# A change to a kernel

A Trainium2 kernel in Tile for eight cores. Each change is traced through the code before it is run; then its result is given, and at the end why.

## The inputs

From the reference program:

~~~python
kernel_name = 'mk_seq_preln_d2_jaxref_r4_e1b466'
~~~

The reference program's inputs, by name, type and shape, before any split over the cores:

~~~text
L0_attn_x: bfloat16 [1, 2048, 512]
L0_attn_W_xproj: bfloat16 [96, 512]
L0_attn_W_dt: bfloat16 [512, 64]
L0_attn_b_dt: bfloat16 [512]
L0_attn_A_log: bfloat16 [512, 16]
L0_attn_D_param: bfloat16 [512]
L0_ffn_SU_ug: bfloat16 [512]
L0_ffn_SU_dp: bfloat16 [2048]
L0_ffn_Wscale_ug: bfloat16 [4096]
L0_ffn_Wscale_dp: bfloat16 [512]
L0_ffn_W_up: bfloat16 [2048, 512]
L0_ffn_W_gate: bfloat16 [2048, 512]
L0_ffn_W_down: bfloat16 [512, 2048]
L1_attn_W_in: bfloat16 [2048, 512]
L1_attn_conv_w: bfloat16 [1024, 1024]
L1_attn_W_x: bfloat16 [160, 1024]
L1_attn_W_dt: bfloat16 [1024, 128]
L1_attn_b_dt: bfloat16 [1024]
L1_attn_D: bfloat16 [1024]
L1_attn_W_out: bfloat16 [512, 1024]
L1_ffn_gate_w: bfloat16 [64, 512]
L1_ffn_wg: bfloat16 [64, 512, 192]
L1_ffn_wu: bfloat16 [64, 512, 192]
L1_ffn_wd: bfloat16 [64, 192, 512]
~~~

## The kernel

This version passes the check below. Lines that stand in the diff are not repeated here, as marked.

~~~python
import numpy as np
import concourse.bass as bass
import concourse.tile as tile
from concourse import mybir
dt = mybir.dt
F16, BF, F32, U32 = dt.float16, dt.bfloat16, dt.float32, dt.uint32
A = mybir.ActivationFunctionType
O = mybir.AluOpType
AX = mybir.AxisListType
G = [list(range(8))]
T = 2048
PARTS = ((0, 1024), (1024, 1024))
ALL8 = ("core_a", "core_b", "hbm")
def input_shard_spec():
    return {
        "L0_attn_A_log": (ALL8, None),
        "L0_ffn_W_up": (ALL8, None),
        "L0_ffn_W_gate": (ALL8, None),
        "L0_ffn_W_down": (ALL8, None),
        "L0_ffn_Wscale_dp": (ALL8,),
        "L1_attn_conv_w": (ALL8, None),
        "L1_attn_D": (ALL8,),
        "L1_attn_W_out": (ALL8, None),
        "L1_ffn_wg": (ALL8, None, None),
        "L1_ffn_wu": (ALL8, None, None),
        "L1_ffn_wd": (ALL8, None, None),
    }
def hadamard(n):
    h = np.ones((1, 1), np.float32)
    while h.shape[0] < n:
        h = np.block([[h, h], [h, -h]])
    return h
def subs_of(la):
    out, o = [], 0
    while o < la:
        n = min(128, la - o)
        out.append((o, n))
        o += n
    return out
def kernel(tc, ins, outs):
    build(tc, ins, outs)
def build(tc, ins, outs, stop=None):
    nc = tc.nc
    out = outs[0]
    PE, ACT, DVE, POOL, SP = nc.tensor, nc.scalar, nc.vector, nc.gpsimd, nc.sync
    nparts = len(PARTS)
    las = [n // 8 for _, n in PARTS]
    psubs = [subs_of(la) for la in las]
    TL = [(h, s, off, n) for h in range(nparts) for s, (off, n) in enumerate(psubs[h])]
    cols, pieces = {}, []
    def add_const(name, arr):
        a = np.zeros((128, arr.shape[1]), np.float32)
        a[: arr.shape[0]] = arr
        o = sum(p.shape[1] for p in pieces)
        cols[name] = (o, arr.shape[1])
        pieces.append(a)
    eye = np.eye(128, dtype=np.float32)
    add_const("I", eye)
    add_const("fold", np.concatenate([np.eye(64), np.eye(64)], 0).astype(np.float32))
    add_const("zero", np.zeros((128, 128), np.float32))
    H = hadamard(128)
    add_const("H", H)
    add_const("Hn", -H)
    for h in range(nparts):
        for s, (off, n) in enumerate(psubs[h]):
            u = (np.arange(n)[:, None] + off <= np.arange(las[h])[None, :]).astype(np.float32)
            add_const(f"U{h}_{s}", u)
    sel = np.zeros((8, 8 * 128), np.float32)
# ... lines 69 to 74 stand in the diff
    c16_d = nc.inline_tensor(cdat.astype(np.float16), name="c16")
    cbf_d = nc.inline_tensor(bdat.astype(ml_dtypes.bfloat16), name="cbf")
# ... lines 77 to 83 stand in the diff
        tc.tile_pool(name="cst", bufs=1) as cst,
        tc.tile_pool(name="wts", bufs=1) as wts,
# ... lines 86 to 101 stand in the diff
        ACT.dma_start(out=c32[:], in_=c32_d[:, :])
        cbf = cst.tile([128, 256], BF, name="cbfs")
        ACT.dma_start(out=cbf[:], in_=cbf_d[:, :])
        c16 = cst.tile([128, cdat.shape[1]], F16, name="c16s")
        ACT.dma_start(out=c16[:], in_=c16_d[:, :])
        def C(name):
            o, w = cols[name]
            return c16[:, o : o + w]
        Ibf = cbf[:, 0:128]
        IIbf = cbf[:64, 128:256]
        iota_s, iota_h, nhalf = c32[:, 0:1], c32[:, 1:2], c32[:, 2:3]
        wxn = raw.tile([96, 512], BF, name="wxn")
        SP.dma_start(out=wxn[:], in_=ins["L0_attn_W_xproj"][:, :])
        wdn = raw.tile([64, 8, 64], BF, name="wdn")
        SP.dma_start(out=wdn[:], in_=ins["L0_attn_W_dt"].rearrange("(s c) r -> c s r", s=8))
        wdT = wts.tile([65, 8, 2, 64], BF, name="wdT")
        for d in range(2):
            ACT.dma_start(out=wdT[64:65, :, d, :], in_=ins["L0_attn_b_dt"].rearrange("(o s c) -> o s c", o=1, s=8))
        alog = raw.tile([128, 8], BF, name="alog")
        for d in range(2):
            ACT.dma_start(out=alog[64 * d : 64 * d + 64, :], in_=ins["L0_attn_A_log"][:, 8 * d : 8 * d + 8])
        Drow = cst.tile([128, 512], BF, name="Drow")
        ACT.dma_start(out=Drow[:], in_=ins["L0_attn_D_param"].rearrange("(o c) -> o c", o=1).broadcast_to([128, 512]))
        Acoef = cst.tile([128, 8], F32, name="Acoef")
        ACT.activation(Acoef[:], alog[:], A.Exp)
        DVE.tensor_scalar(Acoef[:], Acoef[:], -1.0, None, O.mult)
        wxT = wts.tile([64, 8, 96], BF, name="wxT")
        pt = ptp.tile([64, 8, 96], BF, name="tp")
        for s in range(8):
            PE.transpose(pt[:, s, :], wxn[:, 64 * s : 64 * s + 64], Ibf[:96, :96])
        DVE.tensor_copy(wxT[:], pt[:])
        for q in range(2):
            pm = pmm.tile([64, 4, 128], F32, name="mm")
            for s in range(4):
                PE.matmul(pm[:, s, :], lhsT=wdn[:, 4 * q + s, :], rhs=IIbf, start=True, stop=True)
            DVE.tensor_copy(wdT[:64, 4 * q : 4 * q + 4, :, :].rearrange("r s d c -> r s (d c)"), pm[:])
        def layernorm(x_ap, out_ap, n):
            st = sm.tile([128, 6], F32, name="bst")
            DVE.bn_stats(st[:n], x_ap)
            mv = sm.tile([128, 2], F32, name="bmv")
            DVE.bn_aggr(mv[:n], st[:n])
            ve = sm.tile([128, 1], F32, name="bve")
            DVE.tensor_scalar(ve[:n], mv[:n, 1:2], 1e-5, None, O.add)
            rs = sm.tile([128, 1], F32, name="brs")
# ... lines 146 to 179 stand in the diff
            dr = acp.tile([65, la], F16, name=f"dr{h}")
            DVE.memset(dr[64:65, :], 1.0)
# ... lines 182 to 188 stand in the diff
                gg = min(g, 8 - b0)
                pd = pmm.tile([128, g, la], F32, name="mm")
# ... lines 191 to 210 stand in the diff
        SP.dma_start(out=vec[20:21, :], in_=ins["L1_attn_D"].rearrange("(o p) -> o p", o=1))
        SP.dma_start(out=vec[21:23, :], in_=ins["L0_ffn_Wscale_ug"][bass.ds(pid * 256, 256)].rearrange("(k p) -> k p", p=128))
        SP.dma_start(out=vec[23:25, :], in_=ins["L0_ffn_Wscale_ug"][bass.ds(pid * 256 + 2048, 256)].rearrange("(k p) -> k p", p=128))
        wsd = raw.tile([64, 1], BF, name="wsd")
        SP.dma_start(out=wsd[:], in_=ins["L0_ffn_Wscale_dp"].rearrange("(p o) -> p o", o=1))
        wsd32 = raw.tile([64, 1], F32, name="wsd32")
        DVE.tensor_copy(wsd32[:], wsd[:])
        ugn = raw.tile([128, 4, 512], BF, name="ugn", tag="r4", bufs=3)
        SP.dma_start(out=ugn[:, 0:2, :], in_=ins["L0_ffn_W_up"].rearrange("(m p) k -> p m k", p=128))
        SP.dma_start(out=ugn[:, 2:4, :], in_=ins["L0_ffn_W_gate"].rearrange("(m p) k -> p m k", p=128))
        dnn = raw.tile([64, 2048], BF, name="dnn", tag="r4", bufs=3)
        SP.dma_start(out=dnn[:], in_=ins["L0_ffn_W_down"][:, :])
        cvn = raw.tile([128, 1024], BF, name="cvn", tag="r2", bufs=4)
        SP.dma_start(out=cvn[:], in_=ins["L1_attn_conv_w"][:, :])
        wzn = raw.tile([128, 512], BF, name="wzn")
        SP.dma_start(out=wzn[:], in_=ins["L1_attn_W_in"][bass.ds(pid * 128 + 1024, 128), :])
        won = raw.tile([64, 1024], BF, name="won", tag="r2", bufs=4)
        SP.dma_start(out=won[:], in_=ins["L1_attn_W_out"][:, :])
        wix = raw.tile([128, 8, 512], BF, name="wix")
        SP.dma_start(out=wix[:], in_=ins["L1_attn_W_in"][0:1024, :].rearrange("(k p) f -> p k f", p=128))
        gwn = raw.tile([64, 512], BF, name="gwn")
        SP.dma_start(out=gwn[:], in_=ins["L1_ffn_gate_w"][:, :])
        pt = ptp.tile([128, 25], BF, name="tp")
        PE.transpose(pt[:], vec[:], Ibf[:25, :25])
        vT = cst.tile([128, 25], F32, name="vT")
        DVE.tensor_copy(vT[:], pt[:])
        DVE.tensor_scalar(vT[:, 16:20], vT[:, 16:20], float(1.0 / np.sqrt(512.0)), None, O.mult)
        DVE.tensor_scalar(vT[:, 0:16], vT[:, 0:16], float(1.0 / np.sqrt(2048.0)), None, O.mult)
        H4, H16 = hadamard(4), hadamard(16)
        ugs = raw.tile([128, 4, 512], F16, name="ugs", tag="r4", bufs=3)
        for m in range(4):
            ACT.activation(ugs[:, m, :], ugn[:, m, :], A.Copy, scale=vT[:, 21 + m : 22 + m])
        ugT = raw.tile([128, 4, 512], F16, name="ugT", tag="r4", bufs=3)
        for k in range(4):
            pt = ptp.tile([128, 512], F16, name="tp")
# ... lines 246 to 263 stand in the diff
        pt = ptp.tile([128, 16, 64], F16, name="tp")
# ... lines 265 to 271 stand in the diff
                k = 8 * q + b
# ... lines 273 to 280 stand in the diff
        pt = ptp.tile([128, 8, 128], F16, name="tp")
# ... lines 282 to 309 stand in the diff
            PE.transpose(pt[:, k, :], gwn[:, 128 * k : 128 * k + 128], Ibf[:64, :64])
        ACT.copy(gwT[:], pt[:])
        raw_cm.__exit__(None, None, None)
# ... lines 313 to 357 stand in the diff
                    DVE.tensor_copy(carry[:, j : j + 1], hs[:, tn - 1 : tn])
                hc = scp.tile([128, tn], F16, name="hc")
                DVE.tensor_tensor(hc[:], hs[:], ct[:], O.mult)
# ... lines 361 to 382 stand in the diff
            def to_T(src_tiles, name):
                dst = wk.tile([128, 4, la], F16, name=name)
                for s, (off, n) in enumerate(subs):
                    pt = ptp.tile([128, 4, 128], F16, name="tp")
                    for k in range(4):
                        PE.transpose(pt[:, k, :n], src_tiles[s][:n, 128 * k : 128 * k + 128], C("I")[:n, :n])
                    DVE.tensor_copy(dst[:, :, off : off + n], pt[:, :, :n])
                return dst
            def gated(nm, lg, lu, hTt, dst):
                for m0 in range(0, nm, mper):
                    mm = min(mper, nm - m0)
                    pg = pmm.tile([128, mper, la], F32, name="mm")
                    pu = pmm.tile([128, mper, la], F32, name="mm")
                    for m in range(mm):
                        for k in range(4):
                            PE.matmul(pg[:, m, :], lhsT=lg(m0 + m, k), rhs=hTt[:, k, :], start=k == 0, stop=k == 3)
                    for m in range(mm):
                        for k in range(4):
                            PE.matmul(pu[:, m, :], lhsT=lu(m0 + m, k), rhs=hTt[:, k, :], start=k == 0, stop=k == 3)
                    sg = wk.tile([128, mper, la], F16, name="sg")
                    ACT.activation(sg[:, :mm], pg[:, :mm], A.Silu)
                    DVE.tensor_tensor(dst[:, m0 : m0 + mm, :], sg[:, :mm], pu[:, :mm], O.mult)
            x1 = []
            h2 = []
            for s, (off, n) in enumerate(subs):
                t = xr[h, s]
                DVE.tensor_tensor(t[:n].rearrange("p (R c) -> p R c", R=8), xr[h, s][:n].rearrange("p (R c) -> p R c", R=8), yall[h][:n, :, s, :], O.add)
                x1.append(t)
                t2 = wk.tile([128, 512], F16, name="hn")
                layernorm(t[:n], t2[:n], n)
                h2.append(t2)
            h2T = to_T(h2, "hTn")
            aT = acp.tile([128, 16, la], F16, name=f"aT{h}", tag=f"snd{h}")
            gated(16, lambda m, k: WG[:, m // 2, k, 128 * (m % 2) : 128 * (m % 2) + 128], lambda m, k: WU[:, m // 2, k, 128 * (m % 2) : 128 * (m % 2) + 128], h2T, aT)
            x2, h3 = [], []
            for s, (off, n) in enumerate(subs):
                pm = pmm.tile([128, 8, 64], F32, name="mm")
                for k in range(16):
                    PE.matmul(pm[:n], lhsT=aT[:, k, off : off + n], rhs=WD[:, :, k, :], start=k == 0, stop=k == 15)
                t = x1[s]
                DVE.tensor_tensor(t[:n], x1[s][:n], pm[:n].rearrange("p a c -> p (a c)"), O.add)
                x2.append(t)
                t2 = wk.tile([128, 512], F16, name="hn")
                layernorm(t[:n], t2[:n], n)
                h3.append(t2)
            h3T = to_T(h3, "hTn")
            aT3 = acp.tile([128, 8, la], F16, name=f"aT3{h}", tag=f"hT{h}")
            gated(8, lambda m, k: WZ[:, m, k, :], lambda m, k: WF[:, m, k, :], h3T, aT3)
            h4 = []
            for s, (off, n) in enumerate(subs):
                pm = pmm.tile([128, 8, 64], F32, name="mm")
                for k in range(8):
                    PE.matmul(pm[:n], lhsT=aT3[:, k, off : off + n], rhs=WO[:, :, k, :], start=k == 0, stop=k == 7)
                t = x2[s]
                DVE.tensor_tensor(t[:n], x2[s][:n], pm[:n].rearrange("p a c -> p (a c)"), O.add)
                x3[h, s] = t
# ... lines 439 to 453 stand in the diff
                plg = pmm.tile([128, 64], F32, name="mm")
                for k in range(4):
                    PE.matmul(plg[:n], lhsT=h4T[:, k, off : off + n], rhs=gwT[:, k, :], start=k == 0, stop=k == 3)
                lg = sm.tile([128, 64], F32, name="lg")
                DVE.tensor_copy(lg[:n], plg[:n])
                m8 = sm.tile([128, 8], F32, name="m8")
                DVE.max(m8[:n], lg[:n])
                mask = sm.tile([128, 64], F16, name="mask")
                DVE.tensor_scalar(mask[:n], lg[:n], m8[:n, 7:8], None, O.is_ge)
                PE.matmul(pcl[:], lhsT=mask[:n], rhs=C(f"U{h}_{s}")[:n], start=s == 0, stop=s == len(subs) - 1)
                ng_ = sm.tile([128, 1], F32, name="ng")
                DVE.tensor_scalar(ng_[:n], m8[:n, 0:1], -1.0, None, O.mult)
                pe_ = sm.tile([128, 64], F32, name="pe_")
                ACT.activation(pe_[:n], lg[:n], A.Exp, bias=ng_[:n, 0:1])
                ssum = sm.tile([128, 1], F32, name="ssum")
                DVE.scalar_tensor_tensor(pe_[:n], pe_[:n], 1.0, mask[:n], O.mult, O.mult, accum_out=ssum[:n])
                rsum = sm.tile([128, 1], F32, name="rsum")
                DVE.reciprocal(rsum[:n], ssum[:n])
                DVE.tensor_scalar(h4[s][:n, 512:576], pe_[:n], rsum[:n, 0:1], None, O.mult)
                coll(htab[t0 : t0 + tn, :].rearrange("(R i) f -> R i f", R=8)[:, off : off + n, :], h4[s][:n], stream=f"h{h}{s}", repeat="R p f -> S R p f")
            cls = sm.tile([64, la], F16, name="cls")
            DVE.tensor_copy(cls[:], pcl[:])
# ... lines 476 to 485 stand in the diff
        for h, (t0, tn) in enumerate(PARTS):
            la = las[h]
            tot = sm.tile([8, 8], F32, name="tot")
            DVE.tensor_copy(tot[:], cl[h][:, :, la - 1])
            inc = acp.tile([8, 8], F32, name=f"incl{h}")
            DVE.tensor_tensor_scan(inc[:], c32[:8, 4:12], tot[:], 0.0 if h == 0 else prev[:, 7:8], O.mult, O.add)
            prev = inc
            exc = sm.tile([8, 8], F32, name="exc")
            DVE.tensor_tensor(exc[:], inc[:], tot[:], O.subtract)
            cg = cl[h]
            DVE.tensor_tensor(cg[:], cl[h][:], exc[:].unsqueeze(2).broadcast_to([8, 8, la]), O.add)
            cgf = cg[:].rearrange("e R f -> e (R f)")
            for c0 in range(0, tn, 512):
                w = min(512, tn - c0)
                for e in range(8):
                    pc = pmm.tile([128, 512], F32, name="mm")
                    o_, _w = cols["sel"]
                    PE.matmul(pc[:, :w], lhsT=c16[:8, o_ + e * 128 : o_ + e * 128 + 128], rhs=cgf[:, c0 : c0 + w], start=True, stop=True)
                    junk = late.tile([128, 512], BF, name="junk", bufs=1)
                    if e % 2 == 0:
                        DVE.tensor_scalar(junk[:, :w], pc[:, :w], iota_s, 0.0, O.is_le, O.add, accum_out=cnt[:, e, ci : ci + 1])
                    else:
                        junk2 = late.tile([128, 512], BF, name="junk2", bufs=1)
                        ACT.activation(junk2[:, :w], pc[:, :w], A.Sign, bias=iota_h, scale=-1.0, accum_out=cnt[:, e, ci : ci + 1])
                ci += 1
        idf = acp.tile([128, 8], F32, name="idf")
        DVE.reduce_sum(idf[:], cnt[:], AX.X)
        DVE.tensor_scalar(idf[:, 1::2], idf[:, 1::2], 0.5, T / 2.0, O.mult, O.add)
        inv = acp.tile([128, 8], F32, name="inv")
        DVE.tensor_scalar(inv[:], idf[:], float(T), iota_s, O.is_ge, O.mult)
# ... lines 516 to 522 stand in the diff
            DVE.scalar_tensor_tensor(wj[:], xg[:, 512:576], 1.0, eoh[:, e, :], O.mult, O.mult, accum_out=ws[:])
# ... lines 524 to 530 stand in the diff
            for w_, p_ in ((0, pg), (1, pu)):
                for i in range(2):
                    for k in range(4):
                        PE.matmul(p_[:, i, :], lhsT=wgu[:, w_, e, k, 96 * i : 96 * i + 96], rhs=xgT[:, k, :], start=k == 0, stop=k == 3)
            sg = late.tile([96, 2, 128], BF, name="sge")
            ACT.activation(sg[:], pg[:], A.Silu)
            ae = late.tile([96, 2, 128], BF, name="ae")
            DVE.tensor_tensor(ae[:], sg[:], pu[:], O.mult)
# ... lines 539 to 559 stand in the diff
~~~

## The check

Each version is built for the chip and then run in the instruction-level simulator with its race detector on. The run must end, and the outputs must be finite and agree with the reference within bounds. A version can fail by a data race, a semaphore race, a deadlock, NaN or inf, wrong values, a read of memory that it has not written, or a refusal by the build. The simulator fills memory that was never written with NaN and refuses most reads of bytes that still belong to an earlier tile. Tile gives a tile its slot at its first write; tiles of one tag take their slots in the order in which the code first writes them, while other ready work may be reordered; a deadlock over slots is found when the kernel is built.

## Change 1, to the kernel above

~~~diff
--- before.py
+++ after.py
@@ -69,6 +69,12 @@
     for e in range(8):
         sel[e, e * 128 : (e + 1) * 128] = 1
     add_const("sel", sel)
+    selb = np.zeros((32, 16 * 128), np.float32)
+    for j in range(8):
+        for d in range(2):
+            selb[8 * d + j, j * 128 + 64 * d : j * 128 + 64 * d + 64] = 1
+            selb[16 + 8 * d + j, (8 + j) * 128 + 64 * d : (8 + j) * 128 + 64 * d + 64] = 1
+    add_const("selb", selb)
     cdat = np.concatenate(pieces, 1)
     import ml_dtypes
     bdat = np.concatenate([eye, np.concatenate([np.eye(64), np.zeros((64, 64))], 0), np.concatenate([np.eye(64), np.zeros((64, 64))], 0)], 1)
@@ -77,7 +83,6 @@
     sv = np.arange(128, dtype=np.float32)[:, None]
     c32_d = nc.inline_tensor(np.concatenate([sv, sv + 0.5, np.full((128, 1), -0.5, np.float32), np.full((128, 1), 1.0, np.float32)] + [np.ones((128, 8), np.float32)], 1).astype(np.float32), name="c32")
     e64_d = nc.inline_tensor(np.eye(64, dtype=np.float16), name="e64")
-    bcd = [nc.dram_tensor(f"bcd{h}", [32, n], F16) for h, (_, n) in enumerate(PARTS)]
     htab = nc.dram_tensor("htab", [T + 128, 576], F16)
     ytab = [nc.dram_tensor(f"ytab{i}", [T + 128, 512], BF) for i in range(2)]
     with (
@@ -86,16 +91,19 @@
         tc.tile_pool(name="act", bufs=1) as acp,
         tc.tile_pool(name="small", bufs=4) as sm,
         tc.tile_pool(name="wk", bufs=2) as wk,
-        tc.tile_pool(name="pmm", bufs=4, space=bass.MemoryType.PSUM) as pmm,
+        tc.tile_pool(name="pmm", bufs=3, space=bass.MemoryType.PSUM) as pmm,
+        tc.tile_pool(name="pbc", bufs=2, space=bass.MemoryType.PSUM) as pbc,
         tc.tile_pool(name="ptp", bufs=2, space=bass.MemoryType.PSUM) as ptp,
         tc.tile_pool(name="py", bufs=1, space=bass.MemoryType.PSUM) as pyp,
     ):
         pid = nc.sync.partition_id()
+        stg_cm = tc.tile_pool(name="stg", bufs=1, side="right")
+        stg = stg_cm.__enter__()
         raw_cm = tc.tile_pool(name="raw", bufs=1, side="right")
         raw = raw_cm.__enter__()
         xt = {}
         for h, s, off, n in TL:
-            t = acp.tile([128, 512], BF, name=f"xt{h}_{s}")
+            t = acp.tile([128, 512], BF, name=f"xt{h}_{s}", tag=f"xt{h}_{s}")
             SP.dma_start(out=t[:n], in_=ins["L0_attn_x"][0, bass.ds(PARTS[h][0] + off + pid * las[h], n), :])
             xt[h, s] = t
         c32 = cst.tile([128, 12], F32, name="c32s")
@@ -146,34 +154,36 @@
             POOL.tensor_tensor(rs[:n], ve[:n], nhalf[:n], O.pow)
             DVE.tensor_scalar(out_ap, x_ap, mv[:n, 0:1], rs[:n, 0:1], O.subtract, O.mult)
         ncoll = [0]
+        nbig = [0]
+        def big(name):
+            nbig[0] += 1
+            return wts.tile([128, 8, 512], BF, name=name, tag=("WG", "WU", "WD", "WZ", "WF", "WO")[nbig[0] % 6])
+        def multi(items, stream):
+            with tc.collective(replica_groups=G, shared_outs=[i[0] for i in items], sems=1, stream=stream) as cc:
+                inc = 0
+                for dst, src, kind, pat in items:
+                    inc += cc.remote_dma_broadcast_einops(dst, src, remote_sem=cc.sems[0], **{kind: pat})
+                cc.wait_inc(cc.sems[0], inc, acquire=[i[0] for i in items])
         def coll(dst, src, stream=None, repeat=None, rearrange=None):
-            ncoll[0] += 1
-            with tc.collective(replica_groups=G, shared_outs=[dst], sems=1, stream=stream) as cc:
-                inc = cc.remote_dma_broadcast_einops(dst, src, remote_sem=cc.sems[0], repeat=repeat, rearrange=rearrange)
-                cc.wait_inc(cc.sems[0], inc, acquire=[dst])
+            multi([(dst, src, "repeat", repeat) if repeat else (dst, src, "rearrange", rearrange)], stream)
+        hooks = {}
         h1 = {}
-        for h, s, off, n in TL:
-            t = acp.tile([128, 512], F16, name=f"h1_{h}_{s}")
-            layernorm(xt[h, s][:n], t[:n], n)
-            h1[h, s] = t
         xr = {}
-        hT = []
-        snd = []
-        bcs = []
-        for h in range(nparts):
+        rcv, bcg = [], []
+        for h, (t0, tn) in enumerate(PARTS):
             la = las[h]
             ht = acp.tile([128, 8, la], F16, name=f"ht{h}", tag=f"hT{h}")
             for s, (off, n) in enumerate(psubs[h]):
-                hd = wk.tile([128, 8, 2, 64], F16, name="hdup")
-                src = h1[h, s][:n].rearrange("p (s c) -> p s c", s=8)
-                for d in range(2):
-                    DVE.tensor_copy(hd[:n, :, d, :], src)
+                t = acp.tile([128, 512], F16, name=f"h1_{h}_{s}", tag=f"h1_{h}_{s}")
+                layernorm(xt[h, s][:n], t[:n], n)
+                h1[h, s] = t
+                hd = raw.tile([128, 8, 2, 64], F16, name="hdup", bufs=2)
+                DVE.tensor_copy(hd[:n], t[:n].rearrange("p (s c) -> p s c", s=8).unsqueeze(2).broadcast_to([n, 8, 2, 64]))
                 for q in range(2):
                     pt = ptp.tile([128, 4, 128], F16, name="tp")
                     for b in range(4):
                         PE.transpose(pt[:, b, :n], hd[:n, 4 * q + b, :, :].rearrange("p d c -> p (d c)"), C("I")[:n, :n])
                     ACT.copy(ht[:, 4 * q : 4 * q + 4, off : off + n], pt[:, :, :n])
-            hT.append(ht)
             px = pmm.tile([96, la], F32, name="mm")
             for b in range(8):
                 PE.matmul(px[:], lhsT=wxT[:, b, :], rhs=ht[:64, b, :], start=b == 0, stop=b == 7)
@@ -182,7 +192,6 @@
             DVE.tensor_copy(dr[:64, :], px[:64, :])
             bc_s = acp.tile([96, la], F16, name=f"bcs{h}")
             DVE.tensor_copy(bc_s[64:96, :], px[64:96, :])
-            bcs.append(bc_s)
             sd = acp.tile([128, 8, 2, la], F16, name=f"sn{h}", tag=f"snd{h}")
             g = max(1, 512 // la)
             for b0 in range(0, 8, g):
@@ -191,20 +200,19 @@
                 for b in range(gg):
                     PE.matmul(pd[:, b, :], lhsT=wdT[:, b0 + b, :, :].rearrange("r d c -> r (d c)"), rhs=dr[:], start=True, stop=True)
                 ACT.activation(sd[:, b0 : b0 + gg, 0, :], pd[:, :gg, :], A.Softplus)
-            DVE.tensor_tensor(sd[:, :, 1, :], sd[:, :, 0, :], ht[:], O.mult)
-            snd.append(sd)
-        rcv = []
-        for h, (t0, tn) in enumerate(PARTS):
-            la = las[h]
-            coll(bcd[h][:, :].rearrange("n (R f) -> n R f", R=8), bcs[h][64:96, :], stream=f"bc{h}", repeat="R n f -> S n R f")
+                DVE.tensor_tensor(sd[:, b0 : b0 + gg, 1, :], sd[:, b0 : b0 + gg, 0, :], ht[:, b0 : b0 + gg, :], O.mult)
+            bg = acp.tile([32, 8, la], F16, name=f"bcg{h}")
+            bcg.append(bg)
             rc = acp.tile([128, 2, 8, la], F16, name=f"rcv{h}")
-            coll(rc[:], snd[h][:], stream=f"dx{h}", rearrange="R p S k f -> S p k R f")
+            multi([(bg[:], bc_s[64:96, :], "repeat", "R n f -> S n R f"), (rc[:], sd[:], "rearrange", "R p S k f -> S p k R f")], stream=f"dx{h}")
             rcv.append(rc)
-        for h, s, off, n in TL:
-            t = acp.tile([128, 512], F32, name=f"xr{h}_{s}")
-            POOL.tensor_tensor(t[:n], h1[h, s][:n], Drow[:n], O.mult)
-            POOL.tensor_tensor(t[:n], t[:n], xt[h, s][:n], O.add)
-            xr[h, s] = t
+        def make_xr():
+            for h, s, off, n in TL:
+                t = acp.tile([128, 512], F32, name=f"xr{h}_{s}")
+                POOL.tensor_tensor(t[:n], h1[h, s][:n], Drow[:n], O.mult)
+                POOL.tensor_tensor(t[:n], t[:n], xt[h, s][:n], O.add)
+                xr[h, s] = t
+        hooks[0, 5] = [make_xr]
         vec = raw.tile([25, 128], BF, name="vec")
         SP.dma_start(out=vec[0:16, :], in_=ins["L0_ffn_SU_dp"].rearrange("(k p) -> k p", p=128))
         SP.dma_start(out=vec[16:20, :], in_=ins["L0_ffn_SU_ug"].rearrange("(k p) -> k p", p=128))
@@ -246,18 +254,18 @@
             for m in range(4):
                 PE.transpose(pt[:, 128 * m : 128 * m + 128], ugs[:, m, 128 * k : 128 * k + 128], C("I"))
             ACT.copy(ugT[:, k, :], pt[:])
-        wu_s = raw.tile([128, 4, 256], F16, name="wu_s")
-        wg_s = raw.tile([128, 4, 256], F16, name="wg_s")
+        wu_s = stg.tile([128, 4, 256], F16, name="wu_s")
+        wg_s = stg.tile([128, 4, 256], F16, name="wg_s")
         for k in range(4):
             pm = pmm.tile([128, 512], F32, name="mm")
             for kk in range(4):
                 PE.matmul(pm[:], lhsT=C("H") if H4[k, kk] > 0 else C("Hn"), rhs=ugT[:, kk, :], start=kk == 0, stop=kk == 3)
             ACT.activation(wu_s[:, k, :], pm[:, 0:256], A.Copy, scale=vT[:, 16 + k : 17 + k])
             ACT.activation(wg_s[:, k, :], pm[:, 256:512], A.Copy, scale=vT[:, 16 + k : 17 + k])
-        WU = wts.tile([128, 8, 4, 256], F16, name="WU")
-        WG = wts.tile([128, 8, 4, 256], F16, name="WG")
-        coll(WG[:], wg_s[:], stream="wg", repeat="R p k f -> S p R k f")
-        coll(WU[:], wu_s[:], stream="wu", repeat="R p k f -> S p R k f")
+        WU = wts.tile([128, 8, 4, 256], F16, name="WU", tag="WU")
+        WG = wts.tile([128, 8, 4, 256], F16, name="WG", tag="WG")
+        rpt = "R p k f -> S p R k f"
+        hooks[0, 1] = [lambda: multi([(WG[:], wg_s[:], "repeat", rpt), (WU[:], wu_s[:], "repeat", rpt)], "wgu")]
         dns = raw.tile([64, 2048], F16, name="dns", tag="r4", bufs=3)
         ACT.activation(dns[:], dnn[:], A.Copy, scale=wsd32[:, 0:1])
         dnT = raw.tile([128, 16, 64], F16, name="dnT", tag="r2", bufs=4)
@@ -265,7 +273,7 @@
         for k in range(16):
             PE.transpose(pt[:, k, :], dns[:, 128 * k : 128 * k + 128], C("I")[:64, :64])
         ACT.copy(dnT[:], pt[:])
-        wd_s = raw.tile([128, 16, 64], F16, name="wd_s")
+        wd_s = stg.tile([128, 16, 64], F16, name="wd_s")
         for q in range(2):
             pm = pmm.tile([128, 8, 64], F32, name="mm")
             for b in range(8):
@@ -273,8 +281,8 @@
                 for kk in range(16):
                     PE.matmul(pm[:, b, :], lhsT=C("H") if H16[k, kk] > 0 else C("Hn"), rhs=dnT[:, kk, :], start=kk == 0, stop=kk == 15)
             DVE.tensor_tensor(wd_s[:, 8 * q : 8 * q + 8, :], pm[:], vT[:, 8 * q : 8 * q + 8].unsqueeze(2).broadcast_to([128, 8, 64]), O.mult)
-        WD = wts.tile([128, 8, 16, 64], F16, name="WD")
-        coll(WD[:], wd_s[:], stream="wd", repeat="R p k f -> S p R k f")
+        WD = wts.tile([128, 8, 16, 64], F16, name="WD", tag="WD")
+        hooks[0, 4] = [lambda: coll(WD[:], wd_s[:], stream="wd", repeat=rpt)]
         cvs = raw.tile([128, 1024], F16, name="cvs", tag="r2", bufs=4)
         ACT.activation(cvs[:], cvn[:], A.Copy, scale=vT[:, 20:21])
         cvT = raw.tile([128, 8, 128], F16, name="cvT", tag="r2", bufs=4)
@@ -282,28 +290,26 @@
         for k in range(8):
             PE.transpose(pt[:, k, :], cvs[:, 128 * k : 128 * k + 128], C("I"))
         ACT.copy(cvT[:], pt[:])
-        wf_s = raw.tile([128, 4, 128], F16, name="wf_s")
+        wf_s = stg.tile([128, 4, 128], F16, name="wf_s")
         pm = pmm.tile([128, 4, 128], F32, name="mm")
         for i in range(4):
             for k in range(8):
                 PE.matmul(pm[:, i, :], lhsT=wix[:, k, 128 * i : 128 * i + 128], rhs=cvT[:, k, :], start=k == 0, stop=k == 7)
         ACT.copy(wf_s[:], pm[:])
-        wz_s = raw.tile([128, 4, 128], F16, name="wz_s")
+        wz_s = stg.tile([128, 4, 128], F16, name="wz_s")
         pt = ptp.tile([128, 4, 128], BF, name="tp")
         for k in range(4):
             PE.transpose(pt[:, k, :], wzn[:, 128 * k : 128 * k + 128], Ibf)
         ACT.copy(wz_s[:], pt[:])
-        wo_s = raw.tile([128, 8, 64], F16, name="wo_s")
+        wo_s = stg.tile([128, 8, 64], F16, name="wo_s")
         pt = ptp.tile([128, 8, 64], BF, name="tp")
         for k in range(8):
             PE.transpose(pt[:, k, :], won[:, 128 * k : 128 * k + 128], Ibf[:64, :64])
         ACT.copy(wo_s[:], pt[:])
-        WF = wts.tile([128, 8, 4, 128], F16, name="WF")
-        WZ = wts.tile([128, 8, 4, 128], F16, name="WZ")
-        WO = wts.tile([128, 8, 8, 64], F16, name="WO")
-        coll(WZ[:], wz_s[:], stream="wz", repeat="R p k f -> S p R k f")
-        coll(WF[:], wf_s[:], stream="wf", repeat="R p k f -> S p R k f")
-        coll(WO[:], wo_s[:], stream="wo", repeat="R p k f -> S p R k f")
+        WF = wts.tile([128, 8, 4, 128], F16, name="WF", tag="WF")
+        WZ = wts.tile([128, 8, 4, 128], F16, name="WZ", tag="WZ")
+        WO = wts.tile([128, 8, 8, 64], F16, name="WO", tag="WO")
+        hooks[1, 0] = [lambda: multi([(WZ[:], wz_s[:], "repeat", rpt), (WF[:], wf_s[:], "repeat", rpt), (WO[:], wo_s[:], "repeat", rpt)], "wl1")]
         gwT = wts.tile([128, 4, 64], F16, name="gwT")
         pt = ptp.tile([128, 4, 64], BF, name="tp")
         for k in range(4):
@@ -313,45 +319,58 @@
         moe_cm = tc.tile_pool(name="moe", bufs=1, side="right", reuse_waits="tile")
         moe = moe_cm.__enter__()
         wgu = moe.tile([128, 2, 8, 4, 192], BF, name="wgu")
-        SP.dma_start(out=wgu[:, 0], in_=ins["L1_ffn_wg"].rearrange("e (k p) i -> p e k i", p=128))
-        SP.dma_start(out=wgu[:, 1], in_=ins["L1_ffn_wu"].rearrange("e (k p) i -> p e k i", p=128))
         wdm = moe.tile([96, 8, 2, 512], BF, name="wdm")
-        SP.dma_start(out=wdm[:], in_=ins["L1_ffn_wd"].rearrange("e (j p) h -> p e j h", p=96))
+        gated_loads = {}
+        lst = []
+        for e0 in (0, 4):
+            for w_, nm in enumerate(("wg", "wu")):
+                d_ = wgu[:, w_, e0 : e0 + 4]
+                lst.append((wgu[0:1, w_, e0, 0, 0:1], d_, ins[f"L1_ffn_{nm}"][e0 : e0 + 4].rearrange("e (k p) i -> p e k i", p=128)))
+            lst.append((wdm[0:1, e0, 0, 0:1], wdm[:, e0 : e0 + 4], ins["L1_ffn_wd"][e0 : e0 + 4].rearrange("e (j p) h -> p e j h", p=96)))
+        for i, l in enumerate(lst):
+            gated_loads[nparts - 1, i] = [l]
         eoh = cst.tile([128, 8, 64], F16, name="eoh")
         SP.dma_start(out=eoh[:], in_=e64_d[bass.ds(pid * 8, 8), :].rearrange("(o e) c -> o e c", o=1).broadcast_to([128, 8, 64]))
         zt = cst.tile([128, 576], F16, name="zt")
-        DVE.memset(zt[:], 0.0)
+        POOL.memset(zt[:], 0.0)
         SP.dma_start(out=htab[T : T + 128, :], in_=zt[:])
-        ztb = cst.tile([128, 512], BF, name="ztb")
-        DVE.memset(ztb[:], 0.0)
+        ztb = zt[:, 0:512].bitcast(BF)
         for i in range(2):
-            SP.dma_start(out=ytab[i][:, :].rearrange("(a p) f -> p a f", p=128), in_=ztb[:].unsqueeze(1).broadcast_to([128, 17, 512]))
+            gated_loads.setdefault((nparts - 1, 6 + i), []).append((ztb[0:1, 0:1], ytab[i][:, :].rearrange("(a p) f -> p a f", p=128), ztb.unsqueeze(1).broadcast_to([128, 17, 512])))
         scp_cm = tc.tile_pool(name="scan", bufs=2)
         scp = scp_cm.__enter__()
         bcp_cm = tc.tile_pool(name="bc", bufs=2)
         bcp = bcp_cm.__enter__()
         yall = {}
         carry = acp.tile([128, 8], F32, name="carry")
-        for h, (t0, tn) in enumerate(PARTS):
+        osb = cols["selb"][0]
+        def scan_part(h):
+            t0, tn = PARTS[h]
             la = las[h]
             ns = len(psubs[h])
             delta = rcv[h][:, 0].rearrange("p R f -> p (R f)")
             dx = rcv[h][:, 1].rearrange("p R f -> p (R f)")
+            bgf = bcg[h][:].rearrange("n R f -> n (R f)")
             ng = 8 * ns
-            py = pyp.tile([128, 16, 64], F32, name="py")
+            py = pyp.tile([128, 8 * ns, 64], F32, name="py")
             for q in range((ng + 7) // 8):
                 PE.matmul(py[:, 8 * q : 8 * q + 8, :].rearrange("p a c -> p (a c)"), lhsT=C("zero"), rhs=c16[:, 0:512], start=True, stop=False, skip_group_check=True)
             for j in range(8):
+                dA = scp.tile([128, tn], F16, name="dA")
+                ACT.activation(dA[:], delta, A.Exp, scale=Acoef[:, j : j + 1])
                 bt = bcp.tile([128, tn], F16, name="bt")
                 ct = bcp.tile([128, tn], F16, name="ct")
-                for d in range(2):
-                    SP.dma_start(out=bt[64 * d : 64 * d + 64, :], in_=bcd[h][8 * d + j : 8 * d + j + 1, :].broadcast_to([64, tn]))
-                for d in range(2):
-                    SP.dma_start(out=ct[64 * d : 64 * d + 64, :], in_=bcd[h][16 + 8 * d + j : 16 + 8 * d + j + 1, :].broadcast_to([64, tn]))
-                dA = scp.tile([128, tn], F16, name="dA")
-                ACT.activation(dA[:], delta, A.Exp, scale=Acoef[:, j : j + 1])
+                for q, dst in ((j, bt), (8 + j, ct)):
+                    for c0 in range(0, tn, 512):
+                        w = min(512, tn - c0)
+                        pb = pbc.tile([128, 512], F32, name="pb")
+                        PE.matmul(pb[:, :w], lhsT=c16[:32, osb + 128 * q : osb + 128 * q + 128], rhs=bgf[:, c0 : c0 + w], start=True, stop=True)
+                        ACT.copy(dst[:, c0 : c0 + w], pb[:, :w])
                 dBx = scp.tile([128, tn], F16, name="dBx")
-                POOL.tensor_tensor(dBx[:], dx, bt[:], O.mult)
+                mul = POOL.tensor_tensor(dBx[:], dx, bt[:], O.mult)
+                with tc.issue_after(mul.ins):
+                    for fn in hooks.get((h, j), ()):
+                        fn()
                 hs = scp.tile([128, tn], F16, name="hs")
                 DVE.tensor_tensor_scan(hs[:], dA[:], dBx[:], 0.0 if h == 0 else carry[:, j : j + 1], O.mult, O.add)
                 if h + 1 < nparts:
@@ -361,22 +380,22 @@
                 for b in range(8):
                     for s, (off, n) in enumerate(psubs[h]):
                         PE.matmul(py[:n, b * ns + s, :], lhsT=hc[:, b * la + off : b * la + off + n], rhs=C("fold"), start=False, stop=j == 7, skip_group_check=True)
-            ys = acp.tile([128, 8, ns, 64], F16, name=f"ys{h}")
+                for w_, dst_, src_ in gated_loads.get((h, j), ()):
+                    POOL.tensor_scalar(w_, dBx[0:1, 0:1], 0.0, None, O.mult)
+                    SP.dma_start(out=dst_, in_=src_)
+            ys = acp.tile([128, 8, ns, 64], F16, name=f"ys{h}", tag=f"h1_{h}_0" if ns == 1 else f"ys{h}")
             for s, (off, n) in enumerate(psubs[h]):
                 if n < 128:
                     DVE.memset(ys[:], 0.0)
             for s, (off, n) in enumerate(psubs[h]):
                 ACT.copy(ys[:n, :, s, :], py[:n, :ng, :].rearrange("p (b s) c -> p b s c", s=ns)[:, :, s, :])
-            yr = acp.tile([128, 8, ns, 64], F16, name=f"yr{h}")
+            yr = acp.tile([128, 8, ns, 64], F16, name=f"yr{h}", tag=f"xt{h}_0" if ns == 1 else f"yr{h}")
             coll(yr[:], ys[:], stream=f"y{h}", rearrange="R p S s c -> S p R s c")
             yall[h] = yr
-        bcp_cm.__exit__(None, None, None)
-        scp_cm.__exit__(None, None, None)
-        late_cm = tc.tile_pool(name="late", bufs=2, reuse_waits="tile")
-        late = late_cm.__enter__()
         x3 = {}
         cl = {}
-        for h, (t0, tn) in enumerate(PARTS):
+        def ffn_part(h):
+            t0, tn = PARTS[h]
             la = las[h]
             subs = psubs[h]
             mper = max(1, 512 // la)
@@ -439,15 +458,6 @@
                 hx = acp.tile([128, 576], F16, name=f"hx{h}_{s}")
                 layernorm(t[:n], hx[:n, 0:512], n)
                 h4.append(hx)
-            if stop in ("x1", "x2", "x3"):
-                src = {"x1": x1, "x2": x2}.get(stop) or [x3[h, s] for s in range(len(subs))]
-                for s, (off, n) in enumerate(subs):
-                    ob = late.tile([128, 512], BF, name="ob", bufs=1)
-                    DVE.tensor_copy(ob[:n], src[s][:n])
-                    og = late.tile([128, 8, 512], BF, name="og8", tag="big")
-                    coll(og[:n], ob[:n], stream=f"o{h}{s}", repeat="R p f -> S p R f")
-                    SP.dma_start(out=out[0, t0 : t0 + tn, :].rearrange("(R i) f -> i R f", R=8)[off : off + n], in_=og[:n])
-                continue
             h4T = to_T(h4, "hTn")
             pcl = pmm.tile([64, la], F32, name="mm")
             for s, (off, n) in enumerate(subs):
@@ -476,10 +486,15 @@
             cr = acp.tile([8, 8, la], F16, name=f"cr{h}")
             coll(cr[:], cls[:], stream=f"c{h}", rearrange="R (S e) f -> S e R f")
             cl[h] = cr
-        if stop in ("x1", "x2", "x3"):
-            late_cm.__exit__(None, None, None)
-            moe_cm.__exit__(None, None, None)
-            return
+        for h in range(nparts):
+            scan_part(h)
+            if h + 1 < nparts:
+                ffn_part(h)
+        bcp_cm.__exit__(None, None, None)
+        scp_cm.__exit__(None, None, None)
+        late_cm = tc.tile_pool(name="late", bufs=2, reuse_waits="tile")
+        late = late_cm.__enter__()
+        ffn_part(nparts - 1)
         nch_tot = sum((tn + 511) // 512 for _, tn in PARTS)
         cnt = acp.tile([128, 8, nch_tot], F32, name="cnt")
         ci = 0
@@ -516,7 +531,7 @@
         idu = acp.tile([128, 8], U32, name="idu")
         DVE.tensor_tensor(idu[:], idf[:], inv[:], O.add)
         for e in range(8):
-            xg = late.tile([128, 576], F16, name="xg")
+            xg = late.tile([128, 576], F16, name="xg", bufs=4)
             POOL.indirect_dma_start(out=xg[:], out_offset=None, in_=htab[:, :], in_offset=bass.IndirectOffsetOnAxis(ap=idu[:, e : e + 1], axis=0))
             wj = sm.tile([128, 64], F32, name="wj")
             ws = sm.tile([128, 1], F32, name="ws")
@@ -524,7 +539,7 @@
             pt = ptp.tile([128, 4, 128], F16, name="tp")
             for k in range(4):
                 PE.transpose(pt[:, k, :], xg[:, 128 * k : 128 * k + 128], C("I"))
-            xgT = late.tile([128, 4, 128], F16, name="xgT")
+            xgT = late.tile([128, 4, 128], F16, name="xgT", bufs=3)
             DVE.tensor_copy(xgT[:], pt[:])
             pg = pmm.tile([96, 2, 128], F32, name="mm")
             pu = pmm.tile([96, 2, 128], F32, name="mm")
@@ -539,21 +554,22 @@
             po = pmm.tile([128, 512], F32, name="mm")
             for i in range(2):
                 PE.matmul(po[:], lhsT=ae[:, i, :], rhs=wdm[:, e, i, :], start=i == 0, stop=i == 1)
-            oe = late.tile([128, 512], BF, name="oe")
+            oe = late.tile([128, 512], BF, name="oe", bufs=3)
             ACT.activation(oe[:], po[:], A.Copy, scale=ws[:, 0:1])
             POOL.indirect_dma_start(out=ytab[e % 2][:, :], out_offset=bass.IndirectOffsetOnAxis(ap=idu[:, e : e + 1], axis=0), in_=oe[:], in_offset=None, compute_op=O.add)
         for h, s, off, n in TL:
             t0, tn = PARTS[h]
             po = pmm.tile([128, 512], F32, name="mm")
             for i in range(2):
-                yr = late.tile([128, 8, 512], BF, name="yr8", tag="big")
+                yr = big("yr8")
                 coll(yr[:n], ytab[i][t0 : t0 + tn, :].rearrange("(S i) f -> S i f", S=8)[:, off : off + n, :], stream=f"r{h}{s}{i}", rearrange="R S i f -> S i R f")
                 for r in range(8):
                     PE.matmul(po[:n], lhsT=Ibf[:n, :n], rhs=yr[:n, r, :], start=i == 0 and r == 0, stop=i == 1 and r == 7)
             ob = late.tile([128, 512], BF, name="ob", bufs=1)
             DVE.tensor_tensor(ob[:n], po[:n], x3[h, s][:n], O.add)
-            og = late.tile([128, 8, 512], BF, name="og8", tag="big")
+            og = big("og8")
             coll(og[:n], ob[:n], stream=f"o{h}{s}", repeat="R p f -> S p R f")
             SP.dma_start(out=out[0, t0 : t0 + tn, :].rearrange("(R i) f -> i R f", R=8)[off : off + n], in_=og[:n])
         late_cm.__exit__(None, None, None)
         moe_cm.__exit__(None, None, None)
+        stg_cm.__exit__(None, None, None)
~~~

### Trace

1. The diff, hunk by hunk.
 - `selb`, 32 x 2048, joins c16. The DRAM tensors `bcd` go.
 - PSUM: `pmm` 4 to 3, new `pbc` with 2, `py` from 16 to `8 * ns` blocks of 64 columns.
 - A right-hand pool `stg` opens below `raw`.
 - `big`, `multi`, `coll`: one semaphore over several broadcasts; late 8 KiB tiles take weight tags.
 - Preparation loop merged; `hdup` moves to `raw`; `bcg{h}` replaces `bcd`.
 - `make_xr` and the weight collectives become hooks at (h, j). The six slices move to `stg`.
 - wgu, wdm and ytab loads sit behind small POOL writes; `ztb` is a bitcast of `zt`.
 - bt and ct come from one-hot matmuls. `ys`, `yr` share tags with h1, xt.
 - The loops become `scan_part` and `ffn_part`; the `stop` code goes; `late` opens later, with larger bufs and no "big" tag.

2. PSUM banks. With la = 128, `py` is 8*64*4 = 2048 bytes, one bank. The pools need 3 + 2 + 2 + 1 = 8 banks, the eight the Trainium skill gives in its PSUM page. The widest `mm` tile is [128, 4, 128] F32, 2048 bytes. Is three `mm` slots enough? `gated` holds pg and pu; the router holds plg, then pcl; an expert holds pg, pu, po, and the next pg reuses a slot whose readers precede it. The zeroing matmul runs q = 0 only and covers all of `py`. Closed.

3. One-hot rows. For j = 0, bt uses q = 0: rows 0 and 8 feed columns 0–63 and 64–127, the former `8 * d + j`. For j = 7, ct uses q = 15: rows 23 and 31, the former `16 + 8 * d + j`. Row count 32 matches `c16[:32, ...]` and bgf, both starting at partition 0. `ACT.copy` evacuates PSUM to F16 in two 512-column pieces that fill 1024. Each sum has one nonzero term, so no value changes.

4. Who writes bcg? `multi` sends `bc_s[64:96, :]`, written by the copy from px, with "R n f -> S n R f" into [32, 8, 128]. All 32 rows and 8 ranks are filled. rc goes in the same call; `inc +=` sums both, and `wait_inc` waits for the total while acquiring both outputs. A partial count cannot meet that wait.

5. Hooks. (0,1) sends WG and WU; (0,4) WD; (0,5) makes xr; (1,0) sends WZ, WF, WO. `ffn_part(0)` is traced after all of `scan_part(0)` but before `scan_part(1)`, where the (1,0) hook is traced. Does ffn_part(0) then read WZ before anyone has written it? Its line `gated(8, lambda m, k: WZ[:, m, k, :], ...)` is reached from this loop:
 `for h in range(nparts): scan_part(h)`, then `if h + 1 < nparts: ffn_part(h)`.
 For h = 0: scan_part(0), then ffn_part(0) at once. hooks[1, 0] is looked up only in scan_part(1), traced afterwards.

6. Checking that order again. `multi` for WZ, WF and WO is called only through `hooks.get((h, j), ())` inside scan_part, with h = 1, j = 0. No other printed line writes those tiles. ffn_part(0) reads WZ and WF in the second `gated`, and WO in the aT3 matmul, with `x3[0, s]` made from the result. When those reads are traced, the tiles have no writer at all, and by the slot rule no slot either. Tile follows traced program order, so the later collective cannot become the producer; it would be a write after those reads. Every core and every schedule meets this. WG, WU (0,1) and WD (0,4) are written in time; xr too, at (0,5).

7. Remaining tag sharing. ys0 takes h1_0_0 after make_xr read it; yr0 takes xt0_0 likewise, 1024 bytes each. `big` returns WU, WD, WZ, WF, WO, WG in turn, each once, 8192 bytes against 16384 or 8192, all after the last ffn_part. No cycle appears.

8. Gated loads. (1,0) to (1,5) write one element of wgu or wdm from dBx, then SP overwrites the whole piece. (1,6) and (1,7) write zero times a finite value into ztb before the ytab loads. The operands are SBUF, legal for POOL. No gap.

9. Space during the scan, in bytes.
 - cst: 64 + 512 + 7808 + 1024 + 32 + 128 + 1024 + 1152 = 11744.
 - wts: 73728 + 1536 + 2048 + 512 = 77824.
 - act: about 40512. small: about 6016. wk: 6144. scan and bc: 24576.
 - Left total: 166816. Right: stg 9216 + moe 40960 = 50176.
 - Sum: 216992, against about 212992 usable by the Trainium skill's SBUF page (224 KiB less 16 KiB scratch).
 The former version sums to 212128 in its late phase. The excess, about 4000, rests on the estimated small tiles and on the exact scratch size, so a refusal for space is possible.

10. Weighing. Step 6 is certain from the printed order: ffn_part(0) consumes WZ, WF and WO before any write to them. Step 9 is a margin case against an approximate limit. A tile with no first write has no slot when it is read; that is a read of memory never written, whether it shows while building or in the simulator. The forecast is a failure by a read of unwritten weights, with a refusal for space the second candidate.

Verdict before the run: it reads memory that it has not written, or goes out of bounds (chance of passing: 4 in 100).

### Result

The version was refused by the build.

~~~text
ValueError: Not enough space for pool "bc" with 8 kb per partition, max_allocated=0 in MemoryType.SB. There was 3.9375 kb per partition left
Pool allocated at kernel.py:343
~~~

## Trying a fix

Step 9 found it: `bc` needs 8 KiB, 3.9375 KiB remain, so 4160 bytes are missing. `bcg{h}` and `rcv{h}` die before `cr{h}` and `hx{h}_{s}` are written; sharing frees 4096 + 2304. Step 6's late `hooks[1, 0]` needs an earlier key too.

~~~diff
--- before.py
+++ after.py
@@ -202,7 +202,7 @@
                 ACT.activation(sd[:, b0 : b0 + gg, 0, :], pd[:, :gg, :], A.Softplus)
                 DVE.tensor_tensor(sd[:, b0 : b0 + gg, 1, :], sd[:, b0 : b0 + gg, 0, :], ht[:, b0 : b0 + gg, :], O.mult)
-            bg = acp.tile([32, 8, la], F16, name=f"bcg{h}")
+            bg = acp.tile([32, 8, la], F16, name=f"bcg{h}", tag=f"bcg{h}")
             bcg.append(bg)
-            rc = acp.tile([128, 2, 8, la], F16, name=f"rcv{h}")
+            rc = acp.tile([128, 2, 8, la], F16, name=f"rcv{h}", tag=f"rcv{h}")
             multi([(bg[:], bc_s[64:96, :], "repeat", "R n f -> S n R f"), (rc[:], sd[:], "rearrange", "R p S k f -> S p k R f")], stream=f"dx{h}")
             rcv.append(rc)
@@ -310,5 +310,5 @@
         WZ = wts.tile([128, 8, 4, 128], F16, name="WZ", tag="WZ")
         WO = wts.tile([128, 8, 8, 64], F16, name="WO", tag="WO")
-        hooks[1, 0] = [lambda: multi([(WZ[:], wz_s[:], "repeat", rpt), (WF[:], wf_s[:], "repeat", rpt), (WO[:], wo_s[:], "repeat", rpt)], "wl1")]
+        hooks[0, 6] = [lambda: multi([(WZ[:], wz_s[:], "repeat", rpt), (WF[:], wf_s[:], "repeat", rpt), (WO[:], wo_s[:], "repeat", rpt)], "wl1")]
         gwT = wts.tile([128, 4, 64], F16, name="gwT")
         pt = ptp.tile([128, 4, 64], BF, name="tp")
@@ -456,5 +456,5 @@
                 DVE.tensor_tensor(t[:n], x2[s][:n], pm[:n].rearrange("p a c -> p (a c)"), O.add)
                 x3[h, s] = t
-                hx = acp.tile([128, 576], F16, name=f"hx{h}_{s}")
+                hx = acp.tile([128, 576], F16, name=f"hx{h}_{s}", tag=f"rcv{h}" if len(subs) == 1 else f"hx{h}_{s}")
                 layernorm(t[:n], hx[:n, 0:512], n)
                 h4.append(hx)
@@ -484,5 +484,5 @@
             cls = sm.tile([64, la], F16, name="cls")
             DVE.tensor_copy(cls[:], pcl[:])
-            cr = acp.tile([8, 8, la], F16, name=f"cr{h}")
+            cr = acp.tile([8, 8, la], F16, name=f"cr{h}", tag=f"bcg{h}")
             coll(cr[:], cls[:], stream=f"c{h}", rearrange="R (S e) f -> S e R f")
             cl[h] = cr
~~~

Sharing returns 6400 bytes, so about 10.2 KiB stand before `bc` asks for 8. Both new tenants are first written in `ffn_part(h)`, after `scan_part(h)` has read the old ones, so no slot cycle follows. The key (0, 6) writes WZ, WF and WO before `ffn_part(0)`. The main risks are a fault in the new collectives or gated loads that the refusal hid, and the remote reuse of the `bcg{h}` slot. A pass is likelier than not. Chance of passing: 72 in 100.

The patched version passed the check.

The run confirms that the patched version fits and passes; it was not run on a chip. The patch cures the shortage and keeps the change. It gives up separate slots: `cr{h}` and `hx{h}_{s}` now wait for the last uses of `bcg{h}` and `rcv{h}`. The weight send moves ahead of `ffn_part(0)`; `hooks[0, 7]` would also come before its reads. No run tested the `hooks` line or either sharing alone, so the need for the hook move is not proven by a run.

## Why change 1 failed

The deciding rule is that all pools open together must fit one partition. It comes from the message, and the SBUF page's roughly 208 KiB agrees. Before the change the slices lay in `raw`, which closed before `moe` opened, and neither `selb` nor `bcg` existed. These add 9216 + 4096 + 4096 = 17408 bytes to the scan phase. The move of `hdup`, the shared tags of `ys{h}` and `yr{h}`, and the loss of the separate `ztb` take back 4096 + 4096 + 1024 = 9216. The scan phase therefore held 8192 bytes less before the change.

On a chip. The build refuses this version, so no program exists and nothing reaches a chip.

The trace in hindsight. Step 10 went wrong. Step 9 had the cause, and its parts recount correctly, yet step 10 called it "a margin case against an approximate limit" and ranked it second. The former version's 212128 also recounts, and that kernel passed, so the limit lay at or above it. The new sum is 4864 bytes above that figure and 4000 above the stated limit, and so the refusal for space deserved first place. Step 9's excess of 4000 and the run's shortfall differ by 160 bytes.

Step 6 rightly read the order of the calls. The patched version moves that hook to an earlier key, but no run kept the old key with enough space, so how the builder or the simulator would have treated the early read is not known. Step 10 presented it as the failure met first without asking whether a build that lacks space yields any program.

To carry over. When a change keeps a staging pool open into a later phase and adds constants, add up every pool open together in bytes, per phase. If the sum exceeds both the stated limit and the passing version's largest phase, rank the build's refusal above a fault that needs a built program to show itself.
